# A change to a kernel

A Trainium2 kernel in raw Bass. Each change is traced through the code before it is run; then its result is given, and at the end why.

## The inputs

From the reference program:

~~~python
kernel_name = 'mk_xattn_seq_d2_seqx_r8_9d7c83'
~~~

The reference program's inputs, by name, type and shape:

~~~text
x: float32 [32, 64, 128]
ctx_768: float32 [32, 64, 96]
L0_xattn_Wq1: float32 [128, 1024]
L0_xattn_Wk1: float32 [128, 1024]
L0_xattn_Wv1: float32 [128, 1024]
L0_xattn_Wo1: float32 [1024, 128]
L0_xattn_bo1: float32 [128]
L0_xattn_Wq2: float32 [128, 1024]
L0_xattn_Wk2: float32 [96, 1024]
L0_xattn_Wv2: float32 [96, 1024]
L0_xattn_Wo2: float32 [1024, 128]
L0_xattn_bo2: float32 [128]
L0_xattn_Wp: float32 [128, 1024]
L0_xattn_bp: float32 [1024]
L0_xattn_Wf: float32 [512, 128]
L0_xattn_bf: float32 [128]
L0_xattn_g1: float32 [128]
L0_xattn_b1: float32 [128]
L0_xattn_g2: float32 [128]
L0_xattn_b2: float32 [128]
L0_xattn_g3: float32 [128]
L0_xattn_b3: float32 [128]
L1_xattn_Wq: float32 [128, 128]
L1_xattn_bq: float32 [128]
L1_xattn_Wk: float32 [96, 128]
L1_xattn_bk: float32 [128]
L1_xattn_Wv: float32 [96, 128]
L1_xattn_bv: float32 [128]
L1_xattn_Wo: float32 [128, 128]
L1_xattn_bo: float32 [128]
L1_xattn_ln_g: float32 [128]
L1_xattn_ln_b: float32 [128]
L1_xattn_W1: float32 [128, 512]
L1_xattn_b1: float32 [512]
L1_xattn_W2: float32 [512, 128]
L1_xattn_b2: float32 [128]
~~~

## The kernel

This version passes the check below. Parts that the changes do not touch are left out, as marked.

~~~python
import concourse.bass as bass
from concourse import mybir
from contextlib import ExitStack
F32 = mybir.dt.float32
F32R = mybir.dt.float32r
ACT = mybir.ActivationFunctionType
ALU = mybir.AluOpType
AX = mybir.AxisListType
B, N, D, C = 32, 64, 128, 96
H, DH = 16, 64
H1 = D // H
FF = 4 * D
EPS = 1e-5
ROWS = 128
TILES = B * N // ROWS
T = 2
GB = T * ROWS // N
GR = T * ROWS
GROUPS = TILES // T
PAIRS = H // 2
BANK = 512
SELF, CROSS, GEGLU, CROSS2, FFN = range(5)
PHASES = 5
WITH_CTX = (CROSS, CROSS2)
K_BY_DVE = (3, 4)
Z_BY_ACT = (0, 1, 2)
def copiers(kind, i):
    if kind in ("fa", "fb"):
        return 1, 1
    if kind == "wt":
        return (1, 0) if i % 2 == 0 else (0, 1)
    if kind == "k":
# ... lines 33 to 50 stand in the diff
        return self.turn * (2 * scale) + (self.first * scale + offset)
class Counts:
    def __init__(self):
        self.total, self.value, self.uses, self.start = {}, {}, [], {}
        for p in (SELF, CROSS):
            self.fold(p)
        self.x(SELF, 0)
        self.p(SELF, 0)
        self.x(SELF, 1)
        for p in range(PHASES):
            for g in range(GROUPS):
                self.group(p, g)
    def tick(self, name, key, n=1):
        self.total[name] = self.total.get(name, 0) + n
        self.value[(name, *key)] = self.total[name]
    def use(self, kind, p, g, i=0):
        self.tick("full", (kind, p, g, i))
        for name, n in zip(("act", "dve"), copiers("up1" if kind == "up" and p == FFN else kind, i)):
            self.tick(name, (kind, p, g, i), n)
        self.uses.append((kind, p, g, i))
    def fold(self, p):
        for kind, n in (("wt", 6), ("fa", 4), ("fb", 4)):
            for i in range(n):
# ... lines 74 to 81 stand in the diff
            self.tick("rest", (p, g))
        if p in WITH_CTX:
            self.tick(f"ctx{g % 2}", (p, g), 16)
            self.tick("ctx_turned", (p, g))
        self.use("x", p, g)
    def p(self, p, g):
        for kind, n in {SELF: [("k", 8)], CROSS: [("k", 8)], CROSS2: [("qk", 1), ("v", 1)]}.get(p, [("up", 4)]):
            for i in range(n):
                self.use(kind, p, g, i)
# ... lines 91 to 140 stand in the diff
        tail = rest if kind is None else (rest or (0,))
        return self.linear(lambda g: self.value[(*head, step.phase, g, *tail)], step)
    def start_of(self, name, step):
        return self.linear(lambda g: self.start[(name, step.phase, g)], step)
    def bank(self, kind, step, i=0):
        return self.uses.index((kind, step.phase, step.first, i)) % 3
def attention_blocks(nc, w, out):
    cnt = Counts()
    ctx = ExitStack()
    with ctx:
        def sb(name, shape, dt=F32):
            return ctx.enter_context(nc.sbuf_tensor(name, shape, dt))
        def ps(name, shape):
            return ctx.enter_context(nc.psum_tensor(name, shape, F32))
        def sem(name):
            return ctx.enter_context(nc.semaphore(name))
        rows = sb("rows", [ROWS, TILES * D])
        rows2 = sb("rows2", [ROWS, TILES * D])
        ident = sb("ident", [128, 128])
        headmask = sb("headmask", [128, H])
# ... lines 161 to 167 left out
        w2 = sb("w2", [128, FF // 128, D])
        wq1, wo1 = sb("wq1", [D, D]), sb("wo1", [D, D])
        wk1, wv1 = sb("wk1", [C, D]), sb("wv1", [C, D])
# ... lines 171 to 182 stand in the diff
        cT = [sb(f"cT{n}", [C, GR]) for n in range(2)]
        src = [[sb(f"src{n}{m}", [D, GR], F32R) for m in "hr"] for n in range(2)]
        kt = sb("kt", [D, GB, H, N])
# ... lines 186 to 191 left out
        sm = sb("sm", [ROWS, T, H])
        rc = sb("rc", [ROWS, T, H])
# ... lines 194 to 200 stand in the diff
        G1, B1_, G2, B2_, G3, B3_, G4, B4_ = range(8)
        BQ, BK, BP, BF1 = 8, 9, 10, 18
        BO1, BO2, BFF, BO3, BV, BLAST = range(6)
        scp = ps("scp", [128, 4, BANK])
        stage = [ps(f"stage{n}", [128, BANK]) for n in range(3)]
        out0p = ps("out0p", [128, BANK])
        full = sem("stage_full")
        act = sem("stage_copied_act")
        dve = sem("stage_copied_dve")
        scores = sem("scores")
        maxed = sem("maxed")
        shifted = sem("shifted")
        exped = sem("exped")
        summed = sem("summed")
        recip = sem("recip")
        probs = sem("probs")
        turned = sem("turned")
        pt_act = sem("pt_act")
        pt_dve = sem("pt_dve")
        out0 = sem("out0")
        stated = sem("stated")
        meaned = sem("meaned")
        epsed = sem("epsed")
        rooted = sem("rooted")
        normed = sem("normed")
        biased = sem("biased")
        summed2 = sem("summed2")
        high = sem("high")
        rest = sem("rest")
        ctx_loaded = [sem("ctx_loaded0"), sem("ctx_loaded1")]
        ctx_turned = sem("ctx_turned")
        gelued = sem("gelued")
        masked = sem("masked")
        normr = sem("normr")
        loaded_rows = sem("loaded_rows")
        loaded_w = [sem("loaded_w0"), sem("loaded_w1")]
        loaded_small = sem("loaded_small")
        loaded_ffn = sem("loaded_ffn")
        made_ident = sem("made_ident")
        made_mask = sem("made_mask")
        made_half = sem("made_half")
        made_vb = sem("made_vb")
        raw_free = sem("raw_free")
        high_w = sem("high_w")
        rest_w = sem("rest_w")
        stored = sem("stored")
        scale = {SELF: DH ** -0.5, CROSS: DH ** -0.5, CROSS2: H1 ** -0.5}
# ... lines 248 to 260 stand in the diff
            for key, name in zip("kqv", ("Wk", "Wq", "Wv")):
                k = C if p == CROSS and key != "q" else D
# ... lines 263 to 273 left out
        def value_copy(s, i, b):
            t, e, c = i // 4, i // 2 % 2, i % 2
            bank = stage[cnt.bank("z", s, i)]
            return (zt[64 * e:64 * e + 64, 2 * t + b, 4 * c:4 * c + 4, :],
                    bank[64 * b:64 * b + 64, :].rearrange("p (a d) -> p a d", a=4))
        block = ctx.enter_context(nc.Block())
        @block.sync
        def _(sp):
# ... lines 282 to 298 left out
            def load_ctx(step):
                sp.dma_start(ctx_in[step.parity][:, :, :],
                             c[:, bass.ds(step.at(T), T), :]).then_inc(ctx_loaded[step.parity], 16)
            for p in WITH_CTX:
                for g in range(2):
                    if p == CROSS2:
                        sp.wait_ge(ctx_turned, cnt.at("ctx_turned", Step(CROSS, GROUPS - 2 + g)))
# ... lines 306 to 321 stand in the diff
        @block.tensor
        def _(pe):
            def stage_for(kind, step, i=0):
                n = cnt.uses.index((kind, step.phase, step.first, i))
                return n, stage[n % 3]
            def wait_stage(n, group):
                if group is not None:
                    into = n - cnt.start[("uses", group.phase, group.first)]
                    if into == 2:
                        pe.wait_ge(dve, cnt.start_of("dve", group))
                    if into < 3:
                        return
# ... lines 334 to 345 stand in the diff
                nc.tensor.matmul(dst, wh, mr, start=False, stop=False)
# ... lines 347 to 395 left out
            def p_step(s, group):
# ... lines 397 to 424 left out
                else:
                    if s.turn is None and s.first == 0:
                        pe.wait_ge(rest_w, 1 if s.phase == GEGLU else 2)
                    for i in range(4):
# ... lines 429 to 434 left out
                        else:
# ... lines 436 to 450 stand in the diff
                    t, e, c = i // 4, i // 2 % 2, i % 2
                    n, bank = stage_for("z", s, i)
                    wait_stage(n, s)
                    last = three(bank[:, :], [m[0:k, t * ROWS:(t + 1) * ROWS] for m in src[s.parity]],
                                 [m[0:k, e, 4 * c:4 * c + 4, :] for m in fold_b[s.phase]])
                    last.then_inc(full, 1)
# ... lines 457 to 467 left out
            def out_step(s, t):
                if t == 0:
                    bank, done = out0p, out0
                else:
                    n, bank = stage_for("out1", s)
# ... lines 473 to 479 stand in the diff
                for a in range(PAIRS):
                    for b in range(2):
# ... lines 482 to 486 left out
                        else:
# ... lines 488 to 525 stand in the diff
                    if two:
# ... lines 527 to 530 left out
                    for t in range(T):
                        for i in range(FF // 128):
                            last = nc.tensor.matmul(bank[:, t * D:(t + 1) * D],
# ... lines 534 to 539 stand in the diff
            x_step(Step(SELF, 0), None)
# ... lines 541 to 545 left out
        def _(sc):
# ... lines 547 to 556 left out
            def copy(dst, s):
                return nc.scalar.activation(dst, s, ACT.Copy)
            def fold(p):
# ... lines 560 to 566 left out
                for kind, dst in (("fa", fold_a[p]), ("fb", fold_b[p])):
                    for i in range(4):
                        c, e = divmod(i, 2)
                        sc.wait_ge(full, cnt.at("full", s0, i, kind=kind))
                        bank = stage[cnt.bank(kind, s0, i)]
# ... lines 572 to 581 stand in the diff
                if s.phase in (SELF, CROSS):
                    for i in which:
                        if i in K_BY_DVE:
                            continue
                        sc.wait_ge(full, cnt.at("full", s, i, kind="k"))
                        copy(*key_copy(s, i)).then_inc(act, 1)
# ... lines 588 to 596 stand in the diff
                        bank = stage[cnt.bank("up", s, i)]
                        if s.phase == GEGLU:
                            if i >= 2:
                                sc.wait_ge(dve, cnt.at("dve", s, i - 2, kind="up"))
                            nc.scalar.activation(ge[i % 2][:, :], bank[:, GR:2 * GR], ACT.Gelu,
                                                 bias=cols[:, BP + 4 + i:BP + 5 + i]).then_inc(gelued, 1)
                        else:
                            nc.scalar.activation(hid[par][:, i, :], bank[:, 0:GR], ACT.Gelu,
                                                 bias=cols[:, BF1 + i:BF1 + i + 1]).then_inc(act, 1)
# ... lines 606 to 639 stand in the diff
                    if two:
                        x_step(two)
            sc.wait_ge(loaded_small, 16 * 18)
# ... lines 643 to 652 left out
        def _(ve):
            def fold(p):
# ... lines 655 to 661 left out
                for kind, dst in (("fa", fold_a[p]), ("fb", fold_b[p])):
                    for i in range(4):
                        c, e = divmod(i, 2)
                        ve.wait_ge(act, cnt.at("act", s0, i, kind=kind))
                        bank = stage[cnt.bank(kind, s0, i)]
                        nc.vector.tensor_tensor(parts(kind, dst[1], c, e, k),
# ... lines 668 to 675 stand in the diff
                last.then_inc(stated, 1)
                ve.wait_ge(stated, cnt.at("stats", s))
                nc.vector.tensor_copy(seen[:, :], stats[s.parity][:, T - 1, 0:1])
# ... lines 679 to 684 stand in the diff
                        .then_inc(normed, 1)
                    return
                ve.wait_ge(rooted, cnt.at("rstd", s))
                buf = rows2 if s.phase == FFN else rows
                for t in range(T):
# ... lines 690 to 714 stand in the diff
                        for b in range(2):
                            for e in range(2):
# ... lines 717 to 719 left out
                                last = nc.vector.tensor_tensor(
                                    vb[par][64 * e:64 * e + 64, 2 * t + b, :, e * (H1 + 1):e * (H1 + 1) + H1],
# ... lines 722 to 728 stand in the diff
                                                       ge[i % 2][:, :], op0=ALU.add, op1=ALU.mult).then_inc(dve, 1)
            def max_step(s, t):
                ve.wait_ge(scores, cnt.at("scores", s, t))
                sc3 = scp[:, 2 * t:2 * t + 2, :].rearrange("p c (h n) -> p (c h) n", n=N)
                nc.vector.tensor_reduce(mx[:, t, :], sc3, AX.X, ALU.max).then_inc(maxed, 1)
                ve.wait_ge(maxed, cnt.at("max", s, t))
                nc.vector.tensor_tensor(halves(pr[t][:, :]), sc3, mx[:, t, :, None].to_broadcast([ROWS, H, N]),
                                        ALU.subtract).then_inc(shifted, 1)
            def sum_step(s, t):
                ve.wait_ge(exped, cnt.at("exp", s, t))
                nc.vector.tensor_reduce(sm[:, t, :], halves(pr[t][:, :]), AX.X, ALU.add).then_inc(summed, 1)
                ve.wait_ge(summed, cnt.at("sums", s, t))
                nc.vector.reciprocal(rc[:, t, :], sm[:, t, :]).then_inc(recip, 1)
            def out_step(s, t):
# ... lines 743 to 756 left out
                else:
                    r = row_slice(rows, s, t)
# ... lines 759 to 805 stand in the diff
            fold(SELF)
            fold(CROSS)
            ve.wait_ge(loaded_rows, 64)
# ... lines 809 to 820 stand in the diff
            gp.wait_ge(made_ident, 1)
# ... lines 822 to 828 stand in the diff
                                    pattern=[[-H1, H]], channel_multiplier=1).then_inc(made_mask, 1)
            gp.wait_ge(made_mask, 2)
# ... lines 831 to 834 left out
            gp.wait_ge(made_vb, 2)
            for n in range(2):
                for e in range(2):
# ... lines 838 to 849 stand in the diff
                gp.wait_ge(normed, cnt.at("normed", s))
# ... lines 851 to 859 left out
            def rest_step(s):
                if s.phase == CROSS2:
                    return
                k = C if s.phase == CROSS else D
                gp.wait_ge(high, cnt.at("high", s))
# ... lines 865 to 893 stand in the diff
                rstd_step(Step(SELF, g))
                bias_step(Step(SELF, g))
                rest_step(Step(SELF, g))
# ... lines 897 to 903 stand in the diff
    import concourse.bacc as _bacc
# ... lines 905 to 917 left out
~~~

## The check

Each version is built for the chip and then run in the instruction-level simulator with its race detector on. The run must end, and the outputs must be finite and agree with the reference within bounds. A version can fail by a data race, a semaphore race, a deadlock, NaN or inf, wrong values, a read of memory that it has not written, or a refusal by the build. The simulator fills memory that was never written with NaN and refuses most reads of bytes that still belong to an earlier tile.

## Change 1, to the kernel above

~~~diff
--- before.py
+++ after.py
@@ -33,18 +33,20 @@
         return (0, 1) if i in K_BY_DVE else (1, 0)
     if kind == "z":
         return (2, 0) if i in Z_BY_ACT else (1, 1)
-    if kind in ("qk", "at", "up1"):
+    if kind in ("x", "qk", "at", "up1"):
         return 1, 0
     return 0, 1
 class Step:
-    def __init__(self, phase, first, turn=None):
-        self.phase, self.first, self.turn = phase, first, turn
+    def __init__(self, phase, first, turn=None, turns=1):
+        self.phase, self.first, self.turn, self.turns = phase, first, turn, turns
         self.parity = first % 2
     def ahead(self, k):
         if self.first + k < GROUPS:
-            return Step(self.phase, self.first + k, self.turn)
+            return Step(self.phase, self.first + k, self.turn, self.turns)
         assert self.turn is None
         return Step(self.phase + 1, self.first + k - GROUPS) if self.phase + 1 < PHASES else None
+    def before(self):
+        return Step(self.phase, self.first - 1, self.turn, self.turns) if self.first > 0 else None
     def at(self, scale, offset=0):
         if self.turn is None:
             return self.first * scale + offset
@@ -74,8 +76,10 @@
                 self.use(kind, p, 0, i)
     def x(self, p, g):
         if p != CROSS2:
-            for name in ("stats", "mean", "eps", "rstd", "biased"):
+            for name in ("stats", "mean", "rstd", "biased"):
                 self.tick(name, (p, g))
+            if p == FFN:
+                self.tick("summed2", (p, g))
         self.tick("normed", (p, g))
         if p != CROSS2:
             self.tick("high", (p, g))
@@ -91,50 +95,73 @@
                 if kind == "up" and p == GEGLU:
                     self.tick("gelu", (p, g, i))
         if p == CROSS2:
-            self.tick("masked", (p, g))
+            for t in range(T):
+                self.tick("masked", (p, g, t))
     def group(self, p, g):
         self.start[("act", p, g)] = self.total["act"]
         self.start[("dve", p, g)] = self.total["dve"]
         self.start[("uses", p, g)] = len(self.uses)
         one, two = Step(p, g).ahead(1), Step(p, g).ahead(2)
-        if p in (SELF, CROSS, CROSS2):
+        if p in (SELF, CROSS):
             for t in range(T):
-                for name in ("scores", "max", "shifted", "exp"):
-                    self.tick(name, (p, g, t))
-                if p != CROSS2:
-                    for name in ("sums", "recip", "probs"):
-                        self.tick(name, (p, g, t))
-            if one:
-                self.p(one.phase, one.first)
-            if p != CROSS2:
-                for i in range(8):
-                    self.use("z", p, g, i)
+                self.softmax(p, g, t)
+            self.p(one.phase, one.first)
+            for i in range(8):
+                self.use("z", p, g, i)
             for t in range(T):
-                for c in range(2):
-                    self.tick("turned", (p, g, t, c))
-                self.tick("pt_act", (p, g, t))
-                self.tick("pt_dve", (p, g, t))
-            if two:
-                self.x(two.phase, two.first)
+                self.turned(p, g, t)
+            self.x(two.phase, two.first)
             self.tick("out0", (p, g))
             self.use("out1", p, g)
-            if p == CROSS2:
-                for t in range(T):
-                    self.tick("norm", (p, g, t))
-                self.use("at", p, g)
-                self.use("wo", p, g)
+        elif p == CROSS2:
+            if one.phase == CROSS2:
+                self.p(one.phase, one.first)
+            self.softmax(p, g, 1)
+            if g > 0:
+                self.finish(p, g - 1)
+            self.turned(p, g, 0)
+            self.x(two.phase, two.first)
+            self.tick("out0", (p, g))
+            self.turned(p, g, 1)
+            if one.phase == CROSS2:
+                self.softmax(one.phase, one.first, 0)
+            else:
+                self.p(one.phase, one.first)
+            self.use("out1", p, g)
+            for t in range(T):
+                self.tick("norm", (p, g, t))
+            if one.phase != CROSS2:
+                self.finish(p, g)
         else:
             if one:
                 self.p(one.phase, one.first)
             if two:
                 self.x(two.phase, two.first)
             self.use("down", p, g)
+            if one and one.phase == CROSS2:
+                self.softmax(one.phase, one.first, 0)
+    def softmax(self, p, g, t):
+        for name in ("scores", "max", "shifted", "exp"):
+            self.tick(name, (p, g, t))
+        if p != CROSS2:
+            for name in ("sums", "recip", "probs"):
+                self.tick(name, (p, g, t))
+    def turned(self, p, g, t):
+        for c in range(2):
+            self.tick("turned", (p, g, t, c))
+        self.tick("pt_act", (p, g, t))
+        if p != CROSS2:
+            self.tick("pt_dve", (p, g, t))
+    def finish(self, p, g):
+        self.use("at", p, g)
+        self.use("wo", p, g)
     def linear(self, of, step):
         v = of(step.first)
         if step.turn is None:
             return v
         per = of(step.first + 2) - v
-        assert of(step.first + 4) - of(step.first + 2) == per, step
+        for n in range(1, step.turns):
+            assert of(step.first + 2 * n) == v + n * per, step
         return step.turn * per + v
     def at(self, name, step, *rest, kind=None):
         head = (name,) if kind is None else (name, kind)
@@ -171,12 +198,11 @@
         cols = sb("cols", [128, 22])
         bias = sb("bias", [128, 6, D])
         neghalf = sb("neghalf", [128, T])
-        eps = sb("eps", [128, T])
         seen = sb("seen", [ROWS, 1])
         ctx_in = [sb(f"ctx_in{n}", [ROWS, T, C]) for n in range(2)]
         stats = [sb(f"stats{n}", [128, T, 6]) for n in range(2)]
         mv = [sb(f"mv{n}", [128, T, 2]) for n in range(2)]
-        veps = sb("veps", [128, T])
+        veps = [sb(f"veps{n}", [128, T]) for n in range(2)]
         rstd = [sb(f"rstd{n}", [128, T]) for n in range(2)]
         xn = sb("xn", [ROWS, T, D])
         xT = [sb(f"xT{n}", [D, GR]) for n in range(2)]
@@ -194,7 +220,7 @@
         pt = [sb(f"pt{t}", [128, PAIRS, ROWS]) for t in range(T)]
         ge = [sb(f"ge{n}", [128, GR]) for n in range(2)]
         hid = [sb(f"hid{n}", [128, FF // 128, GR]) for n in range(2)]
-        qT, kT = sb("qT", [D, GR]), sb("kT", [D, GR])
+        qT, kT = ([sb(f"{m}T{n}", [D, GR]) for n in range(2)] for m in "qk")
         vb = [sb(f"vb{n}", [128, GB, PAIRS, 2 * (H1 + 1)]) for n in range(2)]
         att = sb("att", [ROWS, T, D])
         attT = sb("attT", [D, GR])
@@ -248,13 +274,17 @@
         kdim = {SELF: D, CROSS: C}
         def row_slice(buf, step, t=0, n=1):
             return buf[:, bass.ds(step.at(T * D, t * D), n * D)]
-        def each_group(eng, body):
+        def each_group(eng, body, tail_ffn=2):
             for p in range(PHASES):
-                with eng.Fori(0, GROUPS // 2 - 1) as turn:
-                    body(Step(p, 0, turn))
-                    body(Step(p, 1, turn))
-                body(Step(p, GROUPS - 2))
-                body(Step(p, GROUPS - 1))
+                lead, tail = (2 if p == CROSS2 else 0), (tail_ffn if p == FFN else 2)
+                for g in range(lead):
+                    body(Step(p, g))
+                turns = (GROUPS - tail - lead) // 2
+                with eng.Fori(0, turns) as turn:
+                    body(Step(p, lead, turn, turns))
+                    body(Step(p, lead + 1, turn, turns))
+                for g in range(GROUPS - tail, GROUPS):
+                    body(Step(p, g))
         def halves(ap):
             return ap.rearrange("p (h n) -> p h n", n=N)
         def loads_of(p):
@@ -306,16 +336,16 @@
                     load_ctx(Step(p, g))
                 with sp.Fori(0, GROUPS // 2 - 1) as turn:
                     for g in range(2):
-                        sp.wait_ge(ctx_turned, cnt.at("ctx_turned", Step(p, g, turn)))
-                        load_ctx(Step(p, g + 2, turn))
+                        sp.wait_ge(ctx_turned, cnt.at("ctx_turned", Step(p, g, turn, GROUPS // 2 - 1)))
+                        load_ctx(Step(p, g + 2, turn, GROUPS // 2 - 1))
             o = out.rearrange("b n d -> (b n) d").rearrange("(t p) d -> p t d", p=ROWS)
             def store(step):
                 sp.wait_ge(dve, cnt.at("dve", step, kind="down"))
                 sp.dma_start(o[:, bass.ds(step.at(T), T), :],
                              row_slice(rows2, step, 0, T).rearrange("p (t d) -> p t d", d=D)).then_inc(stored, 16)
             with sp.Fori(0, GROUPS // 2 - 1) as turn:
-                store(Step(FFN, 0, turn))
-                store(Step(FFN, 1, turn))
+                store(Step(FFN, 0, turn, GROUPS // 2 - 1))
+                store(Step(FFN, 1, turn, GROUPS // 2 - 1))
             store(Step(FFN, GROUPS - 2))
             store(Step(FFN, GROUPS - 1))
             sp.wait_ge(stored, 16 * GROUPS)
@@ -334,12 +364,12 @@
                 elif n < 3:
                     return
                 kind, p, g, i = cnt.uses[n - 3]
-                turn = group.turn if group is not None else None
+                turn, turns = (group.turn, group.turns) if group is not None else (None, 1)
                 a, v = copiers("up1" if kind == "up" and p == FFN else kind, i)
                 if a:
-                    pe.wait_ge(act, cnt.at("act", Step(p, g, turn), i, kind=kind))
+                    pe.wait_ge(act, cnt.at("act", Step(p, g, turn, turns), i, kind=kind))
                 if v:
-                    pe.wait_ge(dve, cnt.at("dve", Step(p, g, turn), i, kind=kind))
+                    pe.wait_ge(dve, cnt.at("dve", Step(p, g, turn, turns), i, kind=kind))
             def three(dst, weights, moving, start=True):
                 (wh, wr), (mh, mr) = weights, moving
                 nc.tensor.matmul(dst, wh, mh, start=start, stop=False)
@@ -436,15 +466,16 @@
                             last = three(bank[:, 0:GR], [m[:, i * 128:(i + 1) * 128] for m in w1_s],
                                          [m[:, :] for m in src[par]])
                         last.then_inc(full, 1)
-            def scores_step(s):
-                stat = qT if s.phase == CROSS2 else xT[s.parity]
-                for t in range(T):
-                    for c in range(2):
-                        for b in range(2):
-                            last = nc.tensor.matmul(scp[64 * b:64 * b + 64, 2 * t + c, :],
-                                                    stat[:, (2 * t + b) * N:(2 * t + b + 1) * N],
-                                                    kt[:, 2 * t + b, 8 * c:8 * c + 8, :], start=True, stop=True)
-                    last.then_inc(scores, 1)
+            def scores_step(s, t):
+                if s.phase == CROSS2:
+                    pe.wait_ge(masked, cnt.at("masked", s, t))
+                stat = (qT if s.phase == CROSS2 else xT)[s.parity]
+                for c in range(2):
+                    for b in range(2):
+                        last = nc.tensor.matmul(scp[64 * b:64 * b + 64, 2 * t + c, :],
+                                                stat[:, (2 * t + b) * N:(2 * t + b + 1) * N],
+                                                kt[:, 2 * t + b, 8 * c:8 * c + 8, :], start=True, stop=True)
+                last.then_inc(scores, 1)
             def z_step(s):
                 k = kdim[s.phase]
                 for i in range(8):
@@ -473,7 +504,8 @@
                     wait_stage(n, s)
                     done = full
                 pe.wait_ge(pt_act, cnt.at("pt_act", s, t))
-                pe.wait_ge(pt_dve, cnt.at("pt_dve", s, t))
+                if s.phase != CROSS2:
+                    pe.wait_ge(pt_dve, cnt.at("pt_dve", s, t))
                 if s.phase != CROSS2 and t == 0:
                     pe.wait_ge(act, cnt.at("act", s, 7, kind="z"))
                     pe.wait_ge(dve, cnt.at("dve", s, 7, kind="z"))
@@ -488,38 +520,56 @@
                             last = nc.tensor.matmul(bank[64 * b:64 * b + 64, 0:D], pt[t][:, a, 64 * b:64 * b + 64],
                                                     zt[:, 2 * t + b, a, :], start=(a == 0), stop=(a == PAIRS - 1))
                 last.then_inc(done, 1)
+            def at_step(s, group):
+                n, bank = stage_for("at", s)
+                wait_stage(n, group)
+                pe.wait_ge(dve, cnt.at("dve", s, kind="out1"))
+                for t in range(T):
+                    last = nc.tensor.transpose(bank[:, t * ROWS:(t + 1) * ROWS], att[:, t, :], ident[:, :])
+                last.then_inc(full, 1)
+            def wo_step(s, group):
+                n, bank = stage_for("wo", s)
+                wait_stage(n, group)
+                pe.wait_ge(act, cnt.at("act", s, kind="at"))
+                for t in range(T):
+                    last = nc.tensor.matmul(bank[:, t * D:(t + 1) * D], attT[:, t * ROWS:(t + 1) * ROWS],
+                                            wo1[:, :], start=True, stop=True)
+                last.then_inc(full, 1)
             def group(s):
                 one, two = s.ahead(1), s.ahead(2)
                 pe.wait_ge(act, cnt.start_of("act", s))
                 pe.wait_ge(dve, cnt.start_of("dve", s) - 1)
-                if s.phase in (SELF, CROSS, CROSS2):
-                    if s.phase == CROSS2:
-                        pe.wait_ge(masked, cnt.at("masked", s))
-                    scores_step(s)
-                    if one:
-                        p_step(one, s)
-                    if s.phase != CROSS2:
-                        z_step(s)
+                if s.phase in (SELF, CROSS):
+                    scores_step(s, 0)
+                    scores_step(s, 1)
+                    p_step(one, s)
+                    z_step(s)
                     turn_step(s, 0)
                     turn_step(s, 1)
-                    if two:
-                        x_step(two, s)
+                    x_step(two, s)
                     out_step(s, 0)
                     out_step(s, 1)
-                    if s.phase == CROSS2:
-                        n, bank = stage_for("at", s)
-                        wait_stage(n, s)
-                        pe.wait_ge(dve, cnt.at("dve", s, kind="out1"))
-                        for t in range(T):
-                            last = nc.tensor.transpose(bank[:, t * ROWS:(t + 1) * ROWS], att[:, t, :], ident[:, :])
-                        last.then_inc(full, 1)
-                        n, bank = stage_for("wo", s)
-                        wait_stage(n, s)
-                        pe.wait_ge(act, cnt.at("act", s, kind="at"))
-                        for t in range(T):
-                            last = nc.tensor.matmul(bank[:, t * D:(t + 1) * D], attT[:, t * ROWS:(t + 1) * ROWS],
-                                                    wo1[:, :], start=True, stop=True)
-                        last.then_inc(full, 1)
+                elif s.phase == CROSS2:
+                    before, last = s.before(), one.phase != CROSS2
+                    if not last:
+                        p_step(one, s)
+                    scores_step(s, 1)
+                    if before:
+                        at_step(before, s)
+                    turn_step(s, 0)
+                    if before:
+                        wo_step(before, s)
+                    x_step(two, s)
+                    out_step(s, 0)
+                    turn_step(s, 1)
+                    if last:
+                        p_step(one, s)
+                    else:
+                        scores_step(one, 0)
+                    out_step(s, 1)
+                    if last:
+                        at_step(s, s)
+                        wo_step(s, s)
                 else:
                     if one:
                         p_step(one, s)
@@ -534,6 +584,8 @@
                                                     hid[s.parity][:, i, t * ROWS:(t + 1) * ROWS], wd[:, i, :],
                                                     start=(i == 0), stop=(i == FF // 128 - 1))
                     last.then_inc(full, 1)
+                    if one and one.phase == CROSS2:
+                        scores_step(one, 0)
             pe.wait_ge(made_ident, 2)
             fold(SELF)
             fold(CROSS)
@@ -572,10 +624,21 @@
                         copy(parts(kind, dst[0], c, e, k),
                              bank[0:k, :].rearrange("p (q d) -> p q d", q=4)).then_inc(act, 1)
             def x_step(s):
+                sc.wait_ge(full, cnt.at("full", s, kind="x"))
+                bank = stage[cnt.bank("x", s)]
+                if s.phase == CROSS2:
+                    last = copy(xT[s.parity][:, :], bank[:, 0:GR])
+                else:
+                    g = {SELF: G1, CROSS: G2, GEGLU: G3, FFN: G4}[s.phase]
+                    last = nc.scalar.activation(xT[s.parity][:, :], bank[:, 0:GR], ACT.Identity,
+                                                scale=cols[:, g:g + 1], bias=cols[:, g + 1:g + 2])
+                if s.phase in WITH_CTX:
+                    last = copy(cT[s.parity][:, :], bank[0:C, GR:2 * GR])
+                last.then_inc(act, 1)
                 if s.phase == CROSS2:
                     return
                 k = C if s.phase == CROSS else D
-                sc.wait_ge(dve, cnt.at("dve", s, kind="x"))
+                sc.wait_ge(act, cnt.at("act", s, kind="x"))
                 copy(src[s.parity][0][0:k, :], (cT if s.phase == CROSS else xT)[s.parity][:, :]).then_inc(high, 1)
             def p_step(s, which=None):
                 par = s.parity
@@ -588,9 +651,9 @@
                 elif s.phase == CROSS2:
                     sc.wait_ge(full, cnt.at("full", s, kind="qk"))
                     bank = stage[cnt.bank("qk", s)]
-                    nc.scalar.activation(qT[:, :], bank[:, 0:GR], ACT.Identity, bias=cols[:, BQ:BQ + 1])
-                    nc.scalar.activation(kT[:, :], bank[:, GR:2 * GR], ACT.Identity, bias=cols[:, BK:BK + 1])\
-                        .then_inc(act, 1)
+                    nc.scalar.activation(qT[par][:, :], bank[:, 0:GR], ACT.Identity, bias=cols[:, BQ:BQ + 1])
+                    nc.scalar.activation(kT[par][:, :], bank[:, GR:2 * GR], ACT.Identity,
+                                         bias=cols[:, BK:BK + 1]).then_inc(act, 1)
                 else:
                     for i in range(4):
                         sc.wait_ge(full, cnt.at("full", s, i, kind="up"))
@@ -606,34 +669,48 @@
             def exp_step(s, t):
                 sc.wait_ge(shifted, cnt.at("shifted", s, t))
                 nc.scalar.activation(pr[t][:, :], pr[t][:, :], ACT.Exp, scale=scale[s.phase]).then_inc(exped, 1)
+            def pt_step(s, t):
+                banks = 2 if s.phase == CROSS2 else 1
+                for c in range(banks):
+                    sc.wait_ge(turned, cnt.at("turned", s, t, c))
+                    last = copy(pt[t][:, 4 * c:4 * c + 4, :],
+                                scp[:, 2 * t + c, :].rearrange("p (q n) -> p q n", q=4))
+                last.then_inc(pt_act, 1)
+            def at_step(s):
+                sc.wait_ge(full, cnt.at("full", s, kind="at"))
+                copy(attT[:, :], stage[cnt.bank("at", s)][:, 0:GR]).then_inc(act, 1)
             def group(s):
                 one, two = s.ahead(1), s.ahead(2)
-                if s.phase in (SELF, CROSS, CROSS2):
+                if s.phase in (SELF, CROSS):
                     exp_step(s, 0)
-                    if one and one.phase in (SELF, CROSS):
+                    if one.phase == GEGLU:
+                        exp_step(s, 1)
+                        p_step(one)
+                    else:
                         p_step(one, range(3))
                         exp_step(s, 1)
                         p_step(one, range(3, 8))
-                    elif one and one.phase == CROSS2:
+                    for i in range(8):
+                        sc.wait_ge(full, cnt.at("full", s, i, kind="z"))
+                        for b in range(2 if i in Z_BY_ACT else 1):
+                            copy(*value_copy(s, i, b)).then_inc(act, 1)
+                    pt_step(s, 0)
+                    pt_step(s, 1)
+                    x_step(two)
+                elif s.phase == CROSS2:
+                    before, last = s.before(), one.phase != CROSS2
+                    if not last:
                         p_step(one)
-                        exp_step(s, 1)
-                    else:
-                        exp_step(s, 1)
-                        if one:
-                            p_step(one)
-                    if s.phase != CROSS2:
-                        for i in range(8):
-                            sc.wait_ge(full, cnt.at("full", s, i, kind="z"))
-                            for b in range(2 if i in Z_BY_ACT else 1):
-                                copy(*value_copy(s, i, b)).then_inc(act, 1)
-                    for t in range(T):
-                        sc.wait_ge(turned, cnt.at("turned", s, t, 0))
-                        copy(pt[t][:, 0:4, :], scp[:, 2 * t, :].rearrange("p (q n) -> p q n", q=4)).then_inc(pt_act, 1)
-                    if two:
-                        x_step(two)
-                    if s.phase == CROSS2:
-                        sc.wait_ge(full, cnt.at("full", s, kind="at"))
-                        copy(attT[:, :], stage[cnt.bank("at", s)][:, 0:GR]).then_inc(act, 1)
+                    exp_step(s, 0)
+                    if before:
+                        at_step(before)
+                    pt_step(s, 0)
+                    x_step(two)
+                    exp_step(s, 1)
+                    pt_step(s, 1)
+                    if last:
+                        p_step(one)
+                        at_step(s)
                 else:
                     if one:
                         p_step(one)
@@ -668,8 +745,6 @@
                                                 bank[0:k, :].rearrange("p (q d) -> p q d", q=4),
                                                 parts(kind, dst[0].bitcast(F32), c, e, k), ALU.subtract).then_inc(dve, 1)
             def stats_step(s):
-                if s.phase == CROSS2:
-                    return
                 buf = rows2 if s.phase == FFN else rows
                 for t in range(T):
                     last = nc.vector.bn_stats(stats[s.parity][:, t, :], row_slice(buf, s, t))
@@ -679,6 +754,9 @@
                 for t in range(T):
                     last = nc.vector.bn_aggr(mv[s.parity][:, t, :], stats[s.parity][:, t, :])
                 last.then_inc(meaned, 1)
+                ve.wait_ge(meaned, cnt.at("mean", s))
+                nc.vector.tensor_scalar(veps[s.parity][:, :], mv[s.parity][:, :, 1], EPS, None, ALU.add)\
+                    .then_inc(epsed, 1)
             def norm_step(s):
                 if s.phase == CROSS2:
                     nc.vector.tensor_copy(xn[:, :, :], row_slice(rows, s, 0, T).rearrange("p (t d) -> p t d", t=T))\
@@ -690,25 +768,13 @@
                     last = nc.vector.tensor_scalar(xn[:, t, :], row_slice(buf, s, t), mv[s.parity][:, t, 0:1],
                                                    rstd[s.parity][:, t:t + 1], ALU.subtract, ALU.mult)
                 last.then_inc(normed, 1)
-            def x_step(s):
-                ve.wait_ge(full, cnt.at("full", s, kind="x"))
-                bank = stage[cnt.bank("x", s)]
-                if s.phase == CROSS2:
-                    last = nc.vector.tensor_copy(xT[s.parity][:, :], bank[:, 0:GR])
-                else:
-                    g = {SELF: G1, CROSS: G2, GEGLU: G3, FFN: G4}[s.phase]
-                    last = nc.vector.tensor_scalar(xT[s.parity][:, :], bank[:, 0:GR], cols[:, g:g + 1],
-                                                   cols[:, g + 1:g + 2], ALU.mult, ALU.add)
-                if s.phase in WITH_CTX:
-                    last = nc.vector.tensor_copy(cT[s.parity][:, :], bank[0:C, GR:2 * GR])
-                last.then_inc(dve, 1)
-            def p_step(s):
+            def p_step(s, which=range(4)):
                 par = s.parity
                 if s.phase in (SELF, CROSS):
                     for i in K_BY_DVE:
                         ve.wait_ge(full, cnt.at("full", s, i, kind="k"))
                         nc.vector.tensor_copy(*key_copy(s, i)).then_inc(dve, 1)
-                elif s.phase == CROSS2:
+                elif s.phase == CROSS2 and which[0] == 0:
                     ve.wait_ge(full, cnt.at("full", s, kind="v"))
                     bank = stage[cnt.bank("v", s)]
                     for t in range(T):
@@ -722,7 +788,7 @@
                                     v, vv, ALU.add)
                     last.then_inc(dve, 1)
                 elif s.phase == GEGLU:
-                    for i in range(4):
+                    for i in which:
                         ve.wait_ge(gelued, cnt.at("gelu", s, i))
                         bank = stage[cnt.bank("up", s, i)]
                         nc.vector.scalar_tensor_tensor(hid[par][:, i, :], bank[:, 0:GR], cols[:, BP + i:BP + i + 1],
@@ -759,47 +825,66 @@
                     last = nc.vector.tensor_tensor(r, bank[:, 0:D], r, ALU.add)
                     if t == 1:
                         last.then_inc(dve, 1)
+            def wo_step(s):
+                ve.wait_ge(full, cnt.at("full", s, kind="wo"))
+                bank = stage[cnt.bank("wo", s)]
+                nc.vector.tensor_tensor(row_slice(rows2, s, 0, T).rearrange("p (t d) -> p t d", t=T),
+                                        bank[:, 0:GR].rearrange("p (t d) -> p t d", t=T),
+                                        bias[:, None, BO3, :].to_broadcast([ROWS, T, D]), ALU.add).then_inc(dve, 1)
             def group(s):
                 one, two = s.ahead(1), s.ahead(2)
-                if two:
+                if s.phase in (SELF, CROSS):
                     stats_step(two)
-                if s.phase in (SELF, CROSS, CROSS2):
                     max_step(s, 0)
                     max_step(s, 1)
-                    if two:
-                        norm_step(two)
-                    if one:
-                        p_step(one)
-                    if s.phase != CROSS2:
-                        sum_step(s, 0)
-                        sum_step(s, 1)
-                        for i in range(8):
-                            if i not in Z_BY_ACT:
-                                ve.wait_ge(full, cnt.at("full", s, i, kind="z"))
-                                nc.vector.tensor_copy(*value_copy(s, i, 1)).then_inc(dve, 1)
+                    norm_step(two)
+                    p_step(one)
+                    sum_step(s, 0)
+                    sum_step(s, 1)
+                    for i in range(8):
+                        if i not in Z_BY_ACT:
+                            ve.wait_ge(full, cnt.at("full", s, i, kind="z"))
+                            nc.vector.tensor_copy(*value_copy(s, i, 1)).then_inc(dve, 1)
                     for t in range(T):
                         ve.wait_ge(turned, cnt.at("turned", s, t, 1))
                         nc.vector.tensor_copy(pt[t][:, 4:8, :],
                                               scp[:, 2 * t + 1, :].rearrange("p (q n) -> p q n", q=4)).then_inc(pt_dve, 1)
-                    if two:
-                        x_step(two)
                     out_step(s, 0)
                     out_step(s, 1)
-                    if s.phase == CROSS2:
-                        ve.wait_ge(full, cnt.at("full", s, kind="wo"))
-                        bank = stage[cnt.bank("wo", s)]
-                        nc.vector.tensor_tensor(row_slice(rows2, s, 0, T).rearrange("p (t d) -> p t d", t=T),
-                                                bank[:, 0:GR].rearrange("p (t d) -> p t d", t=T),
-                                                bias[:, None, BO3, :].to_broadcast([ROWS, T, D]), ALU.add).then_inc(dve, 1)
+                elif s.phase == CROSS2:
+                    before, last = s.before(), one.phase != CROSS2
+                    max_step(s, 0)
+                    if before:
+                        out_step(before, 1)
+                    if two.phase == FFN:
+                        stats_step(two)
+                    norm_step(two)
+                    if not last:
+                        p_step(one)
+                    max_step(s, 1)
+                    if before:
+                        wo_step(before)
+                    out_step(s, 0)
+                    if last:
+                        stats_step(s.ahead(3))
+                        out_step(s, 1)
+                        wo_step(s)
                 else:
-                    if two:
+                    if s.phase == GEGLU:
+                        if two.phase != CROSS2:
+                            stats_step(two)
+                        p_step(one, (0, 1))
                         norm_step(two)
-                    if one:
-                        p_step(one)
-                    if two:
-                        x_step(two)
+                        p_step(one, (2, 3))
+                    elif two:
+                        norm_step(two)
+                        if s.ahead(3):
+                            stats_step(s.ahead(3))
                     ve.wait_ge(full, cnt.at("full", s, kind="down"))
-                    ve.wait_ge(biased, cnt.at("biased", s))
+                    if s.phase == GEGLU:
+                        ve.wait_ge(biased, cnt.at("biased", s))
+                    else:
+                        ve.wait_ge(summed2, cnt.at("summed2", s))
                     bank = stage[cnt.bank("down", s)]
                     r = row_slice(rows if s.phase == GEGLU else rows2, s, 0, T)
                     nc.vector.tensor_tensor(r, bank[:, 0:GR], r, ALU.add).then_inc(dve, 1)
@@ -809,12 +894,10 @@
             ve.wait_ge(loaded_small, 16 * 18)
             stats_step(Step(SELF, 0))
             norm_step(Step(SELF, 0))
-            x_step(Step(SELF, 0))
             stats_step(Step(SELF, 1))
             p_step(Step(SELF, 0))
             norm_step(Step(SELF, 1))
-            x_step(Step(SELF, 1))
-            each_group(ve, group)
+            each_group(ve, group, tail_ffn=4)
         @block.gpsimd
         def _(gp):
             nc.gpsimd.memset(ident[:, :], 0.0).then_inc(made_ident, 1)
@@ -822,7 +905,6 @@
             nc.gpsimd.affine_select(out=ident[:, :], in_=ident[:, :], compare_op=ALU.not_equal, fill=1.0, base=0,
                                     pattern=[[-1, 128]], channel_multiplier=1).then_inc(made_ident, 1)
             nc.gpsimd.memset(neghalf[:, :], -0.5).then_inc(made_half, 1)
-            nc.gpsimd.memset(eps[:, :], EPS).then_inc(made_half, 1)
             nc.gpsimd.memset(headmask[:, :], 1.0).then_inc(made_mask, 1)
             gp.wait_ge(made_mask, 1)
             nc.gpsimd.affine_select(out=headmask[:, :], in_=headmask[:, :], compare_op=ALU.is_ge, fill=0.0, base=0,
@@ -838,12 +920,9 @@
                     one = (e + 1) * (H1 + 1) - 1
                     nc.gpsimd.memset(vb[n][64 * e:64 * e + 64, :, :, one:one + 1], 1.0).then_inc(made_vb, 1)
             def rstd_step(s):
-                if s.phase == CROSS2:
-                    return
-                gp.wait_ge(meaned, cnt.at("mean", s))
-                nc.gpsimd.tensor_tensor(veps[:, :], mv[s.parity][:, :, 1], eps[:, :], ALU.add).then_inc(epsed, 1)
-                gp.wait_ge(epsed, cnt.at("eps", s))
-                nc.gpsimd.tensor_tensor(rstd[s.parity][:, :], veps[:, :], neghalf[:, :], ALU.pow).then_inc(rooted, 1)
+                gp.wait_ge(epsed, cnt.at("rstd", s))
+                nc.gpsimd.tensor_tensor(rstd[s.parity][:, :], veps[s.parity][:, :], neghalf[:, :], ALU.pow)\
+                    .then_inc(rooted, 1)
             def bias_step(s):
                 if s.phase == CROSS2:
                     return
@@ -865,29 +944,39 @@
                 hp, rp = src[s.parity]
                 nc.gpsimd.tensor_tensor(rp[0:k, :], (cT if s.phase == CROSS else xT)[s.parity][:, :],
                                         hp.bitcast(F32)[0:k, :], ALU.subtract).then_inc(rest, 1)
-            def mask_step(s):
+            def mask_step(s, group):
                 gp.wait_ge(act, cnt.at("act", s, kind="qk"))
-                for b in range(GB):
-                    last = nc.gpsimd.tensor_tensor(kt[:, b, :, :],
-                                                   kT[:, None, b * N:(b + 1) * N].to_broadcast([D, H, N]),
-                                                   headmask[:, :, None].to_broadcast([D, H, N]), ALU.mult)
-                last.then_inc(masked, 1)
+                for t in range(T):
+                    if group.phase == CROSS2:
+                        gp.wait_ge(scores, cnt.at("scores", group, t))
+                    for b in (2 * t, 2 * t + 1):
+                        last = nc.gpsimd.tensor_tensor(kt[:, b, :, :],
+                                                       kT[s.parity][:, None, b * N:(b + 1) * N].to_broadcast([D, H, N]),
+                                                       headmask[:, :, None].to_broadcast([D, H, N]), ALU.mult)
+                    last.then_inc(masked, 1)
             def group(s):
                 one, two = s.ahead(1), s.ahead(2)
-                if two:
+                if s.phase != FFN and two.phase != CROSS2:
                     rstd_step(two)
+                if s.phase in (SELF, CROSS):
                     bias_step(two)
-                if s.phase in (SELF, CROSS):
                     for t in range(T):
                         gp.wait_ge(recip, cnt.at("recip", s, t))
                         nc.gpsimd.tensor_tensor(halves(pr[t][:, :]), halves(pr[t][:, :]),
                                                 rc[:, t, :, None].to_broadcast([ROWS, H, N]), ALU.mult).then_inc(probs, 1)
-                if one and one.phase == CROSS2:
-                    mask_step(one)
-                if two:
                     rest_step(two)
+                else:
+                    if one and one.phase == CROSS2:
+                        mask_step(one, s)
+                    if one is None or one.phase == FFN:
+                        three = s.ahead(3)
+                        if three:
+                            rstd_step(three)
+                    if two:
+                        rest_step(two)
+                        bias_step(two)
             gp.wait_ge(loaded_small, 16 * 18)
-            gp.wait_ge(made_half, 2)
+            gp.wait_ge(made_half, 1)
             gp.wait_ge(made_mask, 3)
             gp.wait_ge(made_vb, 6)
             for g in range(2):
@@ -897,7 +986,7 @@
             for n, (whole, s) in enumerate(((wp, wp_s), (w1, w1_s))):
                 gp.wait_ge(high_w, n + 1)
                 nc.gpsimd.tensor_tensor(s[1][:, :], whole[:, :], s[0].bitcast(F32)[:, :], ALU.subtract).then_inc(rest_w, 1)
-            each_group(gp, group)
+            each_group(gp, group, tail_ffn=4)
 _OUTS = [((B, N, D), "float32")]
 def kernel(**inputs):
     import numpy as _np
~~~

### Trace

**Step 1. The hunks in order.**
- `copiers`: stage kind `x` is released by `act`, not `dve`.
- `Step`: gains `turns` and `before()`.
- `Counts.x`: drops `eps`, adds `summed2` for FFN. `masked` is ticked per half t.
- `Counts.group`: CROSS2 is skewed, with softmax half 0 of the next group and at/wo of the previous one. GEGLU 7 gets the scores of (CROSS2 0, half 0).
- Buffers: `eps` goes; `veps`, `qT`, `kT` become pairs.
- `each_group`: lead 2 in CROSS2, tail 4 in FFN for DVE and GpSimd.
- SP and `wait_stage`: pass `turns`.
- PE: `scores_step` per half on scp banks 2t and 2t+1; `at_step`, `wo_step`; new CROSS2 order.
- ACT: evacuates `x`, fills all of `pt` in CROSS2.
- DVE: adds `EPS`, new CROSS2 order, `stats_step(s.ahead(3))`, final wait on `summed2`.
- GpSimd: `rstd_step`, `mask_step` and group order change; `made_half` waits for 1.

**Step 2. Loop algebra.** GROUPS is 8. CROSS2 runs groups 0, 1, then 2..5 in two trips, then 6, 7. Stage uses: group 0 has qk, v, x, out1 (4); groups 1..6 have qk, v, at, wo, x, out1 (6). Two groups make 12, a multiple of 3, so the fixed bank index holds. `before()` of group 2 is first=1: out1(1) to out1(3) is 12 uses and 6 `dve` ticks; at(1) to at(3) also spans 12. Starts 2 to 4 and 3 to 5 are 6 `act` and 6 `dve`. The farthest index asked of `linear` is ahead(2) of 3, plus 2, which is 7. In FFN on DVE and GpSimd, ahead(3) of 1 is 4, plus 2 is 6. SP asks for 1+4=5. Every index exists.

**Step 3. Does each engine tick in counted order?** CROSS2 `act`: counted qk(g+1), at(g-1), x(g+2); ACT runs `p_step(one)`, `at_step(before)`, `x_step(two)`. In group 7: at(6), x(FFN 1), four ups, at(7); ACT runs the same. `dve`: out1(g-1) is counted last in group g-1, then v(g+1), wo(g-1). DVE runs `out_step(before, 1)`, `p_step(one)`, `wo_step(before)`. They agree. In SELF, ACT does k copies, z copies, then x, again as counted.

**Step 4. Stage ring.** PE enters on all of `act` and `dve` less one. The last use before any CROSS2 group is down or out1, both DVE, and position 2 waits for the full `dve` start. Group 2: wo at 3 waits for qk(3), x at 4 for v(3), out1 at 5 for at(1). Group 7: uses at6, wo6, x, up0..3, out1, at7, wo7; up3 waits for up0, which ACT releases after `pt_step(s, 1)`, and turned(7,1) precedes the ups on PE. wo7 waits for up3. No bank is reused early.

**Step 5. scp banks.** `scores_step(one, 0)` overwrites banks 0 and 1 holding the turned half 0. Are they read? `out_step(s, 0)` waited for `pt_act`, and in CROSS2 that increment follows both of ACT's bank copies. Banks 2 and 3: the previous `out_step(.., 1)` waited likewise. For CROSS2 0, the CROSS waits on `pt_act` and `pt_dve` came long before.

**Step 6. kt, kT, qT.** Mask half t of g+1 waits for `scores` (g, t), so kt batches 2t and 2t+1 have been read. ACT writes kT[par] for g+3 after full qk(g+3), which PE issues after waiting for masked(g+2, 0), itself after masked(g+1) on GpSimd. qT is last read by scores(g+1,1), before that matmul on PE, whose matmuls complete in order by the Trainium skill's tensor engine page. Closed.

**Step 7. att, attT, vb, out0p, pr.** `out_step(s, 0)` overwrites att half 0; `wo_step(before)` has just waited for full wo(g-1), behind at(g-1). attT for g is written after full at(g), behind wo(g-1). v(g+1) overwrites vb read by out(g-1), whose full DVE waited for. out0p of g+1 follows `at_step(before)`, which waits for dve out1(g), after DVE's read of out0p(g). pr[0] of g+1 waits for scores(g+1,0), issued after turn(g,0).

**Step 8. Single xn.** norm(g+2) follows `max_step(s, 0)`, whose scores PE issued after x(g+1). At CROSS2 0, scores(0,0) comes after x(CROSS2 1) in GEGLU 7. In FFN the previous full `down` or `wo` covers it. At the start, norm(1) follows k of group 0.

**Step 9. xT and the moved x copy.** ACT writes xT and cT, increments `act`, waits for it, then writes src and increments `high`; GpSimd reads after `high`. PE's matmuls in group g+1 start after the full `act` start, which includes x(g+2). ACT's startup order is left out, but `loaded_small` is waited for before it. cols as [P,1] scale and bias on a PSUM input is legal on ScalarE.

**Step 10. Statistics.** stats(s) writes veps[par], then increments `epsed`; norm waits for `rooted`, so GpSimd has read the earlier veps of that parity before stats two groups later. stats(FFN 2) runs in CROSS2 7 after norm(FFN 0) in CROSS2 6; rows2 of group 2 was written in CROSS2 3. stats(FFN 7) is in FFN 4, after wo(7). GpSimd: rstd(FFN 0) in CROSS2 6, FFN 1 and 2 in CROSS2 7, then g+3: one each, in tick order. DVE has its EPS immediate, so one `made_half` increment is enough.

**Step 11. Final wait.** `rest_step(two)` now precedes `bias_step(two)`, so a group's own `rest` no longer covers the GpSimd writes to rows2 of that group. DVE waits for `summed2` in FFN. Is it the last write there? Those lines are left out. Before the change DVE waited only for `biased`, with `rest` covering everything in `bias_step`; that fits a sum issued after the bias, but the printed lines cannot settle it.

**Step 12. Cycles.** GpSimd in CROSS2 6 waits for epsed(FFN 0), which needs max(6,0) and out1(5), both independent of mask(7). In CROSS2 7 it waits for epsed(FFN 2), which needs out0(7) only; rest(FFN 1) is wanted in FFN 0. PE x(two) needs norm, which needs out1(g-1), already issued. turn(s,1) needs exp(s,1), after ACT's x, whose transpose is earlier on PE. In GEGLU 7, `p_step(one, (2, 3))` matches no branch, so v is counted once. No cycle appears.

**Step 13. Space.** Second qT and kT add 2 KiB per partition; the total cannot be formed.

**Step 14. Weighing.** No printed line gives a fault. The riskiest new access is kt being rewritten by halves while PE works, closed by `gp.wait_ge(scores, cnt.at("scores", group, t))`. The remaining doubt is the unseen order of `biased` and `summed2`, which would be a data race if reversed. The forecast is a pass.

Verdict before the run: it passes the check (chance of passing: 84 in 100).

### Result

The version passed the check.

## Why change 1 passed

A near version failed with a data race:

~~~text
RaceCondition: Single-core race (core 0)
READ(rows2) without proper synchronization with prior op WRITE(rows2) which is Pool instruction #154, but this READ is only synchronized with Pool instructions through #153.
Prior Instruction I-5314 :  PL TensorTensor out=[dt.float32@rows2_set:R[Pool_tmp_5311][[2048, 128], [1, 256]]] in=[dt.float32@rows2_set:R[Pool_tmp_5311][[2048, 128], [1, 256]], dt.float32@rows_set:R[Pool_tmp_5315][[2048, 128], [1, 256]]] op=AluOpType.add  update:S[summed2]++1
[cut]
~~~

From that version to this one (the hunks that bear on the fault; 16 others are left out):

~~~diff
--- before.py
+++ after.py
@@ -79,4 +79,6 @@
             for name in ("stats", "mean", "rstd", "biased"):
                 self.tick(name, (p, g))
+            if p == FFN:
+                self.tick("summed2", (p, g))
         self.tick("normed", (p, g))
         if p != CROSS2:
@@ -862,14 +867,23 @@
                     out_step(s, 0)
                     if last:
+                        stats_step(s.ahead(3))
                         out_step(s, 1)
                         wo_step(s)
                 else:
-                    if two:
-                        stats_step(two)
+                    if s.phase == GEGLU:
+                        if two.phase != CROSS2:
+                            stats_step(two)
+                        p_step(one, (0, 1))
                         norm_step(two)
-                    if one:
-                        p_step(one)
+                        p_step(one, (2, 3))
+                    elif two:
+                        norm_step(two)
+                        if s.ahead(3):
+                            stats_step(s.ahead(3))
                     ve.wait_ge(full, cnt.at("full", s, kind="down"))
-                    ve.wait_ge(biased, cnt.at("biased", s))
+                    if s.phase == GEGLU:
+                        ve.wait_ge(biased, cnt.at("biased", s))
+                    else:
+                        ve.wait_ge(summed2, cnt.at("summed2", s))
                     bank = stage[cnt.bank("down", s)]
                     r = row_slice(rows if s.phase == GEGLU else rows2, s, 0, T)
~~~

The change puts `rest_step(two)` before `bias_step(two)` in the non-SELF/CROSS branch. In the kernel before the change `bias_step(two)` came first, so a consumer that needed `rest` came after the GpSimd updates of `rows2`. That cover is gone, so the last FFN add, which reads and writes `rows2`, needs its own wait on the final GpSimd write.

That wait is `ve.wait_ge(summed2, cnt.at("summed2", s))`, whose target value comes from the new `self.tick("summed2", (p, g))` for FFN.

The near version's GpSimd order is not printed; it likely has the same rest-then-bias order. Before the `down` add its only wait on a GpSimd semaphore is `ve.wait_ge(biased, cnt.at("biased", s))`. Its message names the prior write: a Pool TensorTensor that adds `rows` to `rows2` with `update:S[summed2]++1`, instruction #154, while the read is synchronised only through #153. Instruction #153 is likely the one that raises `biased`, and the reader is likely the `down` add; the message names neither.

The rule comes from the message and the code: a wait on an increment that a Pool compute instruction carries covers Pool's compute instructions up to that one, and no later one. The 16 hunks that are left out are not printed, so nothing is claimed about them.

On a chip. No chip run of this version is shown, and a pass in the simulator leaves that open.

The trace in hindsight. The forecast was right. Step 11 decided it: it saw that moving `rest_step` removed the cover that a group's own `rest` gave on `rows2` and that `summed2` replaces it. It rested on the left-out body of `bias_step`; the near version's message settles the doubt, since the `rows2` add itself raises `summed2`, one instruction past what the wait covered. A recount of 8 groups, 4 uses in CROSS2 group 0, 6 in groups 1 to 6 and 10 in group 7, 12 uses and 6 ticks of each of `act` and `dve` per pair of middle groups, and the FFN statistics order agrees with the code. Step 9 also rested on ACT startup lines that are left out.

To carry over. When a producer's steps on one engine are reordered, find each consumer that was covered only by a later step's semaphore, and check that it now waits, directly or through another engine, on the increment carried by the last write it needs or by a later compute instruction of that engine.
